# A change to a kernel

A Trainium2 kernel in raw Bass. Each change is traced through the code before it is run; then its result is given, and at the end why.

## The inputs

From the reference program:

~~~python
kernel_name = 'mk_recurrent_d1_jaxref_r4_871e61'
~~~

The reference program's inputs, by name, type and shape:

~~~text
L0_attn_x: float32 [4, 2048, 256]
L0_attn_Wq: float32 [256, 256]
L0_attn_bq: float32 [256]
L0_attn_lnq_g: float32 [256]
L0_attn_lnq_b: float32 [256]
L0_attn_Wk: float32 [256, 256]
L0_attn_bk: float32 [256]
L0_attn_lnk_g: float32 [256]
L0_attn_lnk_b: float32 [256]
L0_attn_Wv: float32 [256, 256]
L0_attn_bv: float32 [256]
L0_attn_lnv_g: float32 [256]
L0_attn_lnv_b: float32 [256]
L0_attn_Wphi_q: float32 [256, 256]
L0_attn_bphi_q: float32 [256]
L0_attn_Wphi_k: float32 [256, 256]
L0_attn_bphi_k: float32 [256]
L0_attn_lna_g: float32 [256]
L0_attn_lna_b: float32 [256]
L0_attn_W1: float32 [256, 1024]
L0_attn_b1: float32 [1024]
L0_attn_W2: float32 [1024, 256]
L0_attn_b2: float32 [256]
L0_attn_gamma: float32 []
L0_attn_conv_w: float32 [256, 16, 5]
L0_attn_conv_b: float32 [256]
L0_ffn_ln1_weight: float32 [256]
L0_ffn_ln1_bias: float32 [256]
L0_ffn_ln2_weight: float32 [256]
L0_ffn_ln2_bias: float32 [256]
L0_ffn_qkv_weight: float32 [384, 256]
L0_ffn_proj_weight: float32 [256, 256]
L0_ffn_router_weight: float32 [16, 256]
L0_ffn_moe_w1: float32 [16, 512, 256]
L0_ffn_moe_w2: float32 [16, 256, 512]
~~~

## The kernel

This version passes the check below. Parts that the changes do not touch are left out, as marked.

~~~python
from contextlib import ExitStack
import concourse.bass as bass
from concourse import mybir
F32 = mybir.dt.float32
F32R = mybir.dt.float32r
BF16 = mybir.dt.bfloat16
I32 = mybir.dt.int32
U32 = mybir.dt.uint32
ALU = mybir.AluOpType
ACT = mybir.ActivationFunctionType
AX_X = mybir.AxisListType.X
P = 128
S, NB, E = 4, 2048, 256
HALVES = E // P
T = S * NB
TILES = T // P
BT = NB // P
H, D = 16, 16
KVH, REP = 4, 4
QKV = E + 2 * KVH * D
MLP = 1024
NX, FFN = 16, 512
# ... lines 23 to 25 left out
EPS = 1e-5
# ... lines 27 to 29 left out
class Step:
    def __init__(self, half, odd):
        self.half, self.odd, self.n = half, odd, half * 2 + odd
    def back(self, lag):
        turn = self.odd - lag
        return Step(self.half + turn // 2, turn % 2)
def turns(eng, count, lag, body, reach):
    lead = (reach + 1) // 2
    for t in range(2 * lead):
        body(Step(t // 2, t % 2))
    with eng.Fori(lead, count // 2) as half:
        body(Step(half, 0))
        body(Step(half, 1))
    for t in range(count, count + lag):
        body(Step(t // 2, t % 2))
def exists(step, count):
    return not isinstance(step.n, int) or 0 <= step.n < count
def later(step, k):
    return not isinstance(step.n, int) or step.n >= k
def hold(eng, sem, value, passed):
    eng.wait_ge(sem, value)
    if not isinstance(value, int):
        eng.sem_inc(passed, 1)
class Chain:
    def __init__(self, eng, sem, base=0, passed=None):
        self.eng, self.sem, self.base, self.passed, self.done = eng, sem, base, passed, 0
    def __call__(self, ins, held=None):
        ins.then_inc(self.sem, 1)
        self.done += 1
        value = self.base + self.done
        if self.passed or held:
            hold(self.eng, self.sem, value, self.passed or held)
        else:
            self.eng.wait_ge(self.sem, value)
    def also(self, ins):
        ins.then_inc(self.sem, 1)
        self.done += 1
# ... lines 67 to 75 left out
        mm = pe.matmul(dst, lo, mhi, start=False, stop=end)
    return mm
def build(nc, a, out):
    nc.disable_value_cache = True
    ctx = ExitStack()
    with ctx:
        def sb(name, shape, dt=F32, into=ctx):
            return into.enter_context(nc.sbuf_tensor(name, shape, dt))
# ... lines 84 to 91 stand in the diff
        buf_d = nc.dram_tensor("buf_d", (SLOTS, E), F32).ap()
        h2_d = nc.dram_tensor("h2_d", (SLOTS + P, E), F32).ap()
        ident = sb("ident", [P, P])
# ... lines 95 to 100 left out
        neg_half = sb("neg_half", [P, 4])
        ln1w, ln1b = sb("ln1w", [P, HALVES]), sb("ln1b", [P, HALVES])
        ln2w, ln2b = sb("ln2w", [P, HALVES]), sb("ln2b", [P, HALVES])
# ... lines 104 to 119 left out
        front_only = ExitStack()
        tri = sb("tri", [P, P], BF16, into=front_only)
        ones_b = sb("ones_b", [P, P], BF16, into=front_only)
# ... lines 123 to 131 stand in the diff
        zero_row, zero_fill = sem("zero_row"), sem("zero_fill")
        with ExitStack() as own:
# ... lines 134 to 137 left out
            brow_lo = sb("brow_lo", [1, ROWS], F32R, own)
            brow_hi = sb("brow_hi", [1, ROWS], F32R, own)
# ... lines 140 to 146 stand in the diff
                sem("sums_made"), sem("rows_split"), sem("row_two"))
# ... lines 148 to 153 stand in the diff
                def _(pool):
                    pool.memset(wconv[:], 0.0).then_inc(conv_blank, 1)
# ... lines 156 to 163 stand in the diff
                    step(pool.memset(one_col[:], 1.0))
                    step(pool.affine_select(out=ident[:], in_=ident[:], compare_op=ALU.is_equal, fill=0.0,
# ... lines 166 to 194 left out
                @block.sync
# ... lines 196 to 202 stand in the diff
                    load(wphi[:, 0], a["Wphi_q"].rearrange("(j p) n -> p j n", p=P))
                    load(wphi[:, 1], a["Wphi_k"].rearrange("(j p) n -> p j n", p=P))
                    load(w1[:], a["W1"].rearrange("(j p) n -> p j n", p=P))
# ... lines 206 to 214 left out
                    for g in range(H):
                        c = D * (g % 8)
                        sp.dma_start(wconv[c:c + D, g // 8, :, c:c + D], a["conv_t"][g]).then_inc(conv_in, 16)
# ... lines 218 to 226 left out
                def _(act):
                    def load(dst, name):
                        with nc.allow_non_contiguous_dma(reason="vectors down the partitions"):
                            act.dma_start(dst, col(a[name])).then_inc(loaded, 16)
                    for dst, name in ((ln1w[:], "ln1_weight"), (ln1b[:], "ln1_bias"), (ln2w[:], "ln2_weight"),
# ... lines 232 to 234 left out
                                      (b1c[:], "b1")):
# ... lines 236 to 241 stand in the diff
                    act.wait_ge(sums_made, 1)
                    for j in range(HALVES):
                        step(act.activation(w1[:, j], w1[:, j], ACT.Copy, scale=lna[:, 0, j:j + 1]))
# ... lines 245 to 255 stand in the diff
                                      start=j == 0, stop=j == 1)
                    for j in range(HALVES):
                        pe.matmul(bank[3][0:1, 0:E], lnk[:, 1, j:j + 1], wphi[:, 1, j], start=j == 0, stop=j == 1)
                    for n in range(MLP // P):
                        for j in range(HALVES):
# ... lines 261 to 266 stand in the diff
                    dve.wait_ge(loaded, 16 * LOADS)
                    dve.wait_ge(router_in, 16)
                    dve.wait_ge(masks_made, 1)
# ... lines 270 to 275 stand in the diff
                    step(dve.tensor_tensor(phiq_bias[:], bank[2][:, 0:HALVES], bphi[:, 0], ALU.add))
                    step(dve.tensor_tensor(brow[:, ROW_PHIK:ROW_PHIK + E], bank[3][0:1, 0:E], extra[:, 0:E], ALU.add))
                    step(dve.tensor_tensor(b1c[:], bank[4][:, 0:MLP // P], b1c[:], ALU.add))
# ... lines 279 to 287 stand in the diff
                    dve.wait_ge(wa_high, 1)
                    dve.tensor_tensor(wa_s[1][:], wa[:], wa_s[0][:], ALU.subtract).then_inc(wa_high, 1)
                    dve.wait_ge(act_step, 4)
# ... lines 291 to 305 stand in the diff
            score = sb("score", [P, S, H, S], F32, own)
            shifted = sb("shifted", [P, S, H, S], F32, own)
            prob = sb("prob", [P, S, H, S], F32, own)
            top = sb("top", [P, S * H], F32, own)
            total = sb("total", [P, S * H], F32, own)
            attt = sb("attt", [P, HALVES, S * P], F32, own)
            after = [sb(f"after{p}", [P, S, E], F32, own) for p in range(2)]
            stats2 = sb("stats2", [P, S, 6], F32, own)
# ... lines 314 to 320 stand in the diff
            xn1_made = sem("xn1_made")
            xn_turned, xnt_made = sem("xn_turned"), sem("xnt_made")
            qkv_done, qkv_even, qkv_odd = sem("qkv_done"), sem("qkv_even"), sem("qkv_odd")
            mha_step, score_ready, exp_done, prob_made = sem("mha_step"), sem("score_ready"), sem("exp_done"), sem("prob_made")
# ... lines 325 to 335 stand in the diff
            def sums_of(s):
                return bank[6 + s // 2][:, s % 2 * E:(s % 2 + 1) * E]
            with nc.Block() as block:
                @block.sync
                def _(sp):
                    def turn(t):
                        if exists(t, BT):
                            if later(t, 2):
                                sp.wait_ge(xn_made, t.n * S - S)
                            sp.dma_start(x[t.odd][:], rows_of(a["x"], t)).then_inc(x_in[t.odd], 16)
# ... lines 346 to 348 left out
                        if exists(t, BT):
                            sp.wait_ge(after_made, t.n * 2 + 2)
                            sp.dma_start(rows_of(after_d, t), after[t.odd][:]).then_inc(after_out[t.odd], 16)
                            sp.wait_ge(ln2_made, t.n * S + S)
                            sp.dma_start(rows_of(ln2_d, t), ln2[t.odd][:]).then_inc(ln2_out[t.odd], 16)
# ... lines 354 to 356 left out
                    sp.wait_ge(zero_fill, 16 * NX)
                @block.gpsimd
                def _(pool):
                    def inverse_root(out_, var, eps, step, tmp):
                        step(pool.tensor_scalar(tmp, var, eps, None, ALU.add))
                        step(pool.tensor_tensor(out_, tmp, neg_half[:, 0:S], ALU.pow))
                    def turn(t0):
                        t = t0
                        if exists(t, BT):
# ... lines 366 to 379 stand in the diff
                            hold(pool, a_mv, t.n * S + S, pool_passed)
                            step = Chain(pool, a_norm, t.n * A_NORM, pool_passed)
# ... lines 382 to 458 stand in the diff
                            act.wait_ge(a_mv, t.n * S + S)
                            if later(t, 2):
                                act.wait_ge(after_out[t.odd], t.half * 16)
                            for k in range(2):
                                act.activation(after[t.odd][:, 2 * k:2 * k + 2].rearrange("p s e -> p (s e)"), bank[6 + k][:],
                                               ACT.Copy).then_inc(after_made, 1)
# ... lines 465 to 467 left out
                        t = t0.back(2)
                        if exists(t, BT):
# ... lines 470 to 480 stand in the diff
                        for j in range(HALVES):
                            for s in range(S):
# ... lines 483 to 505 stand in the diff
                            if later(t, 1):
                                pe.wait_ge(attt_made, t.n * 2)
                            pe.wait_ge(weighed_made, t.n * 7 + 7)
                            for j in range(HALVES):
                                for i, (s, u) in enumerate(PAIRS):
                                    part = early[t.odd][:, i] if i < 3 else weighed[:, i - 3]
# ... lines 512 to 517 stand in the diff
                                    mm = pe.matmul(bank[6 + s // 2][:, s % 2 * E:(s % 2 + 1) * E], attt[:, j, s * P:(s + 1) * P],
# ... lines 519 to 559 stand in the diff
                    dve.wait_ge(masked_out, 1)
# ... lines 561 to 568 left out
                    def front_stats(t):
                        dve.wait_ge(x_in[t.odd], t.half * 16 + 16)
                        moments([x[t.odd][:, s] for s in range(S)], stats, mv[t.odd], x_stats, x_mv, t)
                    def residual(t):
                        dve.wait_ge(proj_done, t.n * 2 + 2)
# ... lines 574 to 580 stand in the diff
                        dve.wait_ge(qkv_odd, t.n * 2 + 2)
                        step = Chain(dve, mha_step, t.n * MHA)
                        if later(t, 1):
                            dve.wait_ge(mha_step, t.n * MHA)
                        for i, (s, u) in enumerate(PAIRS):
                            key = q[:, u, E:E + KVH * D].rearrange("p (g d) -> p g d", d=D).unsqueeze(2).to_broadcast((P, KVH, REP, D))
                            mul = dve.tensor_tensor(prod[:, i].rearrange("p (g r d) -> p g r d", r=REP, d=D),
                                                    q[:, s, 0:E].rearrange("p (g r d) -> p g r d", r=REP, d=D), key, ALU.mult)
                        step(mul)
                        return step
                    def scores(t, step):
                        for s in range(S):
                            first = PAIRS.index((s, 0))
                            red = dve.tensor_reduce(score[:, s, :, 0:s + 1].rearrange("p h u -> p u h"),
                                                    prod[:, first:first + s + 1].rearrange("p u (h d) -> p u h d", d=D), AX_X, ALU.add)
                        step(red)
                        step(dve.tensor_reduce(top[:], score[:].rearrange("p s h u -> p (s h) u"), AX_X, ALU.max))
                        dve.tensor_tensor(shifted[:].rearrange("p s h u -> p (s h) u"), score[:].rearrange("p s h u -> p (s h) u"),
                                          top[:].unsqueeze(2).to_broadcast((P, S * H, S)), ALU.subtract).then_inc(score_ready, 1)
                    def weigh(t, step):
                        dve.wait_ge(exp_done, t.n + 1)
                        flat = prob[:].rearrange("p s h u -> p (s h) u")
                        step(dve.tensor_reduce(total[:], flat, AX_X, ALU.add))
                        step(dve.reciprocal(total[:], total[:]))
                        dve.tensor_tensor(flat, flat, total[:].unsqueeze(2).to_broadcast((P, S * H, S)), ALU.mult).then_inc(prob_made, 1)
                        dve.wait_ge(prob_made, t.n + 1)
# ... lines 607 to 613 stand in the diff
                                prob[:, s, :, u].rearrange("p (g r) -> p g r", r=REP).unsqueeze(3).to_broadcast((P, KVH, REP, D)),
# ... lines 615 to 637 stand in the diff
            chosen = sb("chosen", [P, TILES, NX], BF16, own)
            counts = sb("counts", [TILES, NX], F32, own)
            before = sb("before", [TILES, TILES, NX], BF16, own)
# ... lines 641 to 655 left out
            with nc.Block() as block:
# ... lines 657 to 671 left out
                def _(act):
                    act.wait_ge(route_step, SHIFTED)
                    act.activation(odds[:], logit, ACT.Exp).then_inc(odds_made, 1)
                    act.wait_ge(route_step, SECOND + 1)
                    act.activation(second[:], second[:], ACT.Exp).then_inc(second_made, 1)
# ... lines 677 to 737 left out
            sem("conv_done"), sem("c_stats"), sem("c_mv"), sem("c_norm"), sem("an_made"), sem("res_step"))
# ... lines 739 to 745 stand in the diff
        F_CHUNKS = MLP // P
# ... lines 747 to 759 left out
        def attend(first, scatters):
# ... lines 761 to 763 left out
            with ExitStack() as mem:
# ... lines 765 to 847 left out
                with nc.Block() as block:
                    @block.sync
                    def _(sp):
# ... lines 851 to 857 left out
                        def load_tile(job):
                            p = job % 2
                            if job >= 2:
                                sp.wait_ge(scattered[p], 32 * (rounds(job) - 1))
                            sp.dma_start(lt[p][:], tile(ln2_d, job)).then_inc(lt_in[p], 16)
# ... lines 863 to 924 left out
                    def _(pool):
                        pool.memset(vn[:, :, :, P:P + 1].rearrange("p i j c -> p (i j) c"), 1.0).then_inc(vn_ones, 1)
                        def inverse_root(n, mv_, step):
                            width = n[0].shape[-1]
                            step.also(pool.tensor_scalar(n[3], mv_[0], -1.0, None, ALU.mult))
                            step(pool.tensor_scalar(n[2], mv_[1], EPS, None, ALU.add))
                            step(pool.tensor_tensor(n[0], n[2], neg_half[:, 0:width], ALU.pow))
                            step(pool.tensor_tensor(n[1], n[3], n[0], ALU.mult))
# ... lines 933 to 936 left out
                        def scatter(job):
                            p = job % 2
                            pool.wait_ge(lt_in[p], 16 * rounds(job))
                            for k in range(2):
                                pool.indirect_dma_start(buf_d, bass.IndirectOffsetOnAxis(to_row[:, job, k:k + 1], axis=0),
                                                        lt[p][:], None, bounds_check=SLOTS - 1,
                                                        oob_is_err=False).then_inc(scattered[p], 16)
# ... lines 944 to 992 left out
                    def _(act):
                        def silu(job):
                            act.wait_ge(job_mixed, job + 1)
                            act.activation(picked[job % RING][:, 1], picked[job % RING][:, 0], ACT.Tanh, scale=0.5).then_inc(job_silu, 1)
                        def norm_x(b, i):
# ... lines 998 to 1000 left out
                            act.activation(xnb[:, i], xa[g % 2][:, k], ACT.Identity,
                                           bias=xnorm[g % 2][:, 1, k:k + 1], scale=xnorm[g % 2][:, 0, k:k + 1]).then_inc(axn_made, 1)
# ... lines 1003 to 1006 left out
                        def first_loop(b, i):
                            if i < BT:
# ... lines 1009 to 1013 left out
                                act.activation(xtile[i % 2][0].rearrange("p j c -> p (j c)"), bank[X_BANK][:, 0:E], ACT.Copy).then_inc(xt_high, 1)
# ... lines 1015 to 1019 left out
                            if 0 <= k < BT:
# ... lines 1021 to 1026 left out
                                for r in range(3):
# ... lines 1028 to 1032 left out
                                    act.activation(dst, src, ACT.Identity, bias=n[:, 1, r:r + 1],
                                                   scale=n[:, 0, r:r + 1]).then_inc(qkvn_made, 1)
# ... lines 1035 to 1046 left out
                        def phi_q(b, g):
                            act.wait_ge(phiq_done, b * (2 * GROUPS) + 2 * g + 2)
                            for j in range(HALVES):
                                act.activation(tq[:, j, g * GROUP * P:(g + 1) * GROUP * P], bank[PHI_BANKS[g][j]][:], ACT.Tanh,
                                               bias=phiq_bias[:, j:j + 1]).then_inc(tq_made, 1)
# ... lines 1052 to 1621 left out
~~~

## The check

Each version is built for the chip and then run in the instruction-level simulator with its race detector on. The run must end, and the outputs must be finite and agree with the reference within bounds. A version can fail by a data race, a semaphore race, a deadlock, NaN or inf, wrong values, a read of memory that it has not written, or a refusal by the build. The simulator fills memory that was never written with NaN and refuses most reads of bytes that still belong to an earlier tile. The race detector takes semaphore waits and drains, with what follows from them, as order. Queue order serves between TensorE's matmuls and transposes, except in the row-tile case below; on another engine it does not order a compute instruction's write after an earlier compute instruction's read, whatever the distance. It also counts as data races, when nothing orders them, two engines on one PSUM bank and 32-partition quadrant, reads included; two matmuls from different row tiles of one tiling mode into one bank and quadrant; and two Pool instructions in which different Q7 cores both read or both write the same 16 partitions, the cores being counted from each operand's start partition. A wait on an engine's compute instruction covers its earlier compute instructions. Most reads of SBUF or PSUM bytes last written under another tensor's name are refused, padding included.

## Change 1, to the kernel above

~~~diff
--- before.py
+++ after.py
@@ -84,8 +84,7 @@
         def sem(name):
             return ctx.enter_context(nc.semaphore(name))
         bank = [ctx.enter_context(nc.psum_tensor(f"bank{i}", [P, 512], F32)) for i in range(8)]
-        dve_passed, pool_passed, pe_passed, sp_passed, act_passed = (
-            sem("dve_passed"), sem("pool_passed"), sem("pe_passed"), sem("sp_passed"), sem("act_passed"))
+        dve_passed, pool_passed = sem("dve_passed"), sem("pool_passed")
         ln2_d = nc.dram_tensor("ln2_d", (T, E), F32).ap()
         after_d = nc.dram_tensor("after_d", (T, E), F32).ap()
         s_d = nc.dram_tensor("s_d", (T, E), F32).ap()
@@ -123,9 +122,10 @@
         earlier = sb("earlier", [TILES, TILES], BF16, into=front_only)
         rank_e = sb("rank_e", [P, NX], into=front_only)
         one_col = sb("one_col", [P, 1], into=front_only)
-        wqkv = sb("wqkv", [P, HALVES, QKV], into=front_only)
+        wqkv = sb("wqkv", [P, HALVES, QKV + NX], into=front_only)
         wproj = sb("wproj", [P, HALVES, E], into=front_only)
-        wrouter = sb("wrouter", [P, HALVES, P], into=front_only)
+        wrouter = sb("wrouter", [P, HALVES, NX], into=front_only)
+        wproj_router = sb("wproj_router", [P, HALVES, NX], into=front_only)
         router_bias = sb("router_bias", [P, NX], into=front_only)
         logits = sb("logits", [P, S, BT, NX], into=front_only)
         zeros = sb("zeros", [P, CAP // P, E], into=front_only)
@@ -140,7 +140,8 @@
             extra = sb("extra", [1, 4 * E], F32, own)
             gamma = sb("gamma", [P, 1], F32, own)
             ones_f = sb("ones_f", [P, P], F32, own)
-            bcast = sb("bcast", [P, 2, HALVES, P], F32, own)
+            bcast = sb("bcast", [P, 3, HALVES, P], F32, own)
+            wproj_t = sb("wproj_t", [P, HALVES, E], F32, own)
             masks_made, loaded, pool_step = sem("masks_made"), sem("loaded"), sem("pool_step")
             conv_blank, conv_in = sem("conv_blank"), sem("conv_in")
             sums_made, rows_split, row_two = (
@@ -148,6 +149,8 @@
             act_step, w1_split, wa_high = sem("act_step"), sem("w1_split"), sem("wa_high")
             zeroed, phi_zero, router_in = sem("zeroed"), sem("phi_zero"), sem("router_in")
             setup_step, rows_blank = sem("setup_step"), sem("rows_blank")
+            wproj_turned, wproj_t_made, router_middled, wproj_routed = (
+                sem("wproj_turned"), sem("wproj_t_made"), sem("router_middled"), sem("wproj_routed"))
             LOADS = 33
             with nc.Block() as block:
                 @block.gpsimd
@@ -156,8 +159,7 @@
                     pool.memset(brow2[:].bitcast(F32), 0.0).then_inc(rows_blank, 1)
                     pool.memset(zeros[:], 0.0).then_inc(zeroed, 1)
                     step = Chain(pool, pool_step)
-                    step(pool.memset(wrouter[:], 0.0))
-                    pool.dma_start(wrouter[:, :, 0:NX], a["router_t"].rearrange("(j p) n -> p j n", p=P)).then_inc(router_in, 16)
+                    pool.dma_start(wrouter[:], a["router_t"].rearrange("(j p) n -> p j n", p=P)).then_inc(router_in, 16)
                     for t in (ident, diag, headmask, headmask_t, tri, earlier, ones_f, ones_b):
                         step(pool.memset(t[:], 1.0))
                     step(pool.memset(neg_half[:], -0.5))
@@ -196,7 +198,7 @@
                 def _(sp):
                     def load(dst, src):
                         sp.dma_start(dst, src).then_inc(loaded, 16)
-                    load(wqkv[:], a["qkv_t"].rearrange("(j p) n -> p j n", p=P))
+                    load(wqkv[:, :, 0:QKV], a["qkv_t"].rearrange("(j p) n -> p j n", p=P))
                     load(wproj[:], a["proj_t"].rearrange("(j p) n -> p j n", p=P))
                     for i, name in enumerate(("Wq", "Wk", "Wv")):
                         load(wa[:, :, i * E:(i + 1) * E], a[name].rearrange("(j p) n -> p j n", p=P))
@@ -236,6 +238,8 @@
                         load(dst, name)
                     act.wait_ge(loaded, 16 * LOADS)
                     act.activation(phik_zero[:], bphi[:, 1], ACT.Tanh).then_inc(phi_zero, 1)
+                    act.wait_ge(wproj_turned, 1)
+                    act.activation(wproj_t[:].rearrange("p c m -> p (c m)"), bank[5][:], ACT.Copy).then_inc(wproj_t_made, 1)
                     step = Chain(act, act_step)
                     step(act.activation(w2_s[0][:], w2[:], ACT.Copy))
                     act.activation(wa_s[0][:], wa[:], ACT.Copy).then_inc(wa_high, 1)
@@ -245,11 +249,16 @@
                     step(act.activation(w1_s[0][:], w1[:], ACT.Copy))
                 @block.tensor
                 def _(pe):
-                    pe.wait_ge(setup_step, 5)
+                    pe.wait_ge(setup_step, 7)
+                    for c in range(HALVES):
+                        for m in range(HALVES):
+                            mm = pe.transpose(bank[5][:, c * E + m * P:c * E + (m + 1) * P], wproj[:, m, c * P:(c + 1) * P], ident[:])
+                    mm.then_inc(wproj_turned, 1)
                     for j in range(HALVES):
-                        pe.matmul(bank[0][:, 0:QKV], bcast[:, 0, j], wqkv[:, j], start=j == 0, stop=j == 1)
-                    for j in range(HALVES):
-                        pe.matmul(bank[1][:, 0:P], bcast[:, 1, j], wrouter[:, j], start=j == 0, stop=j == 1)
+                        pe.matmul(bank[0][:, 0:QKV], bcast[:, 0, j], wqkv[:, j, 0:QKV], start=j == 0, stop=j == 1)
+                    for k in range(2):
+                        for j in range(HALVES):
+                            pe.matmul(bank[1][:, k * NX:(k + 1) * NX], bcast[:, 1 + k, j], wrouter[:, j], start=j == 0, stop=j == 1)
                     for n in range(HALVES):
                         for j in range(HALVES):
                             pe.matmul(bank[2][:, n:n + 1], wphi[:, 0, j, n * P:(n + 1) * P], lnq[:, 1, j:j + 1],
@@ -261,6 +270,13 @@
                             last = pe.matmul(bank[4][:, n:n + 1], w1[:, j, n * P:(n + 1) * P], lna[:, 1, j:j + 1],
                                              start=j == 0, stop=j == 1)
                     last.then_inc(sums_made, 1)
+                    pe.wait_ge(wproj_t_made, 1)
+                    pe.wait_ge(router_middled, HALVES)
+                    for m in range(HALVES):
+                        for c in range(HALVES):
+                            mm = pe.matmul(bank[6][:, m * NX:(m + 1) * NX], wproj_t[:, c, m * P:(m + 1) * P], wqkv[:, c, QKV:QKV + NX],
+                                           start=c == 0, stop=c == 1)
+                    mm.then_inc(wproj_routed, 1)
                 @block.vector
                 def _(dve):
                     step = Chain(dve, setup_step)
@@ -270,6 +286,7 @@
                     for j in range(HALVES):
                         step(dve.tensor_scalar(bcast[:, 0, j], ones_f[:], ln1b[:, j:j + 1], ln1w[:, j:j + 1], ALU.mult, ALU.subtract))
                         step(dve.tensor_scalar(bcast[:, 1, j], ones_f[:], ln2b[:, j:j + 1], None, ALU.mult))
+                        step(dve.tensor_scalar(bcast[:, 2, j], ones_f[:], ln2w[:, j:j + 1], None, ALU.mult))
                     step(dve.tensor_copy(one_rows[:], ones_f[:]))
                     dve.wait_ge(sums_made, 1)
                     step(dve.tensor_copy(router_bias[:], bank[1][:, 0:NX]))
@@ -279,9 +296,11 @@
                     step(dve.tensor_scalar(brow[:, ROW_CONV:ROW_CONV + E], extra[:, E:2 * E], gamma[0:1, 0:1], None, ALU.mult))
                     step(dve.tensor_tensor(brow[:, ROW_OUT:ROW_OUT + E], extra[:, 2 * E:3 * E], extra[:, 3 * E:4 * E], ALU.add))
                     for j in range(HALVES):
-                        for w, g in ((wqkv, ln1w), (wrouter, ln2w)):
-                            step(dve.tensor_scalar(w[:, j], w[:, j], g[:, j:j + 1], None, ALU.mult))
-                        step(dve.scalar_tensor_tensor(wqkv[:, j], bank[0][:, 0:QKV], 1.0 / E, wqkv[:, j], ALU.mult, ALU.add))
+                        step(dve.tensor_scalar(wrouter[:, j], wrouter[:, j], ln2w[:, j:j + 1], None, ALU.mult))
+                        dve.scalar_tensor_tensor(wqkv[:, j, QKV:QKV + NX], bank[1][:, NX:2 * NX], -1.0 / E, wrouter[:, j],
+                                                 ALU.mult, ALU.add).then_inc(router_middled, 1)
+                        step(dve.tensor_scalar(wqkv[:, j, 0:QKV], wqkv[:, j, 0:QKV], ln1w[:, j:j + 1], None, ALU.mult))
+                        step(dve.scalar_tensor_tensor(wqkv[:, j, 0:QKV], bank[0][:, 0:QKV], 1.0 / E, wqkv[:, j, 0:QKV], ALU.mult, ALU.add))
                     dve.tensor_copy(brow_hi[:], brow[:]).then_inc(rows_split, 1)
                     dve.wait_ge(rows_split, 1)
                     dve.tensor_tensor(brow_lo[:], brow[:], brow_hi[:], ALU.subtract).then_inc(rows_split, 1)
@@ -291,15 +310,17 @@
                     dve.tensor_tensor(w1_s[1][:], w1[:], w1_s[0][:], ALU.subtract).then_inc(w1_split, 1)
                     dve.wait_ge(phi_zero, 1)
                     step(dve.tensor_scalar(phik_zero[:], phik_zero[:], 1.0, None, ALU.add))
+                    dve.wait_ge(wproj_routed, 1)
+                    step(dve.tensor_copy(wproj_router[:].rearrange("p m n -> p (m n)"), bank[6][:, 0:HALVES * NX]))
         with ExitStack() as own:
             x = [sb(f"x{p}", [P, S, E], F32, own) for p in range(2)]
             xn = [sb(f"xn{p}", [P, S, E], F32, own) for p in range(2)]
             stats = sb("stats", [P, S, 6], F32, own)
             mv = [sb(f"mv{p}", [P, S, 2], F32, own) for p in range(2)]
-            norm = [sb(f"norm{p}", [P, 8, S], F32, own) for p in range(2)]
+            norm = [sb(f"norm{p}", [P, 10, S], F32, own) for p in range(2)]
             xn1 = sb("xn_twice", [P, S, E], F32, own)
             xnt = sb("xnt", [P, HALVES, S * P], F32, own)
-            qkv = [sb(f"qkv{p}", [P, S, QKV], F32, own) for p in range(2)]
+            qkv = [sb(f"qkv{p}", [P, S, QKV + NX], F32, own) for p in range(2)]
             prod = sb("prod", [P, 10, E], F32, own)
             weighed = sb("weighed", [P, 7, E], F32, own)
             early = [sb(f"early{p}", [P, 3, E], F32, own) for p in range(2)]
@@ -314,7 +335,9 @@
             mv2 = [sb(f"mv2{p}", [P, S, 2], F32, own) for p in range(2)]
             norm2 = [sb(f"norm2{p}", [P, 4, S], F32, own) for p in range(2)]
             ln2 = [sb(f"ln2{p}", [P, S, E], F32, own) for p in range(2)]
-            ln2t = sb("ln2t", [P, HALVES, S * P], F32, own)
+            own_logit = [sb(f"own_logit{p}", [P, S, NX], F32, own) for p in range(2)]
+            att_logit = sb("att_logit", [P, S, NX], F32, own)
+            both_logit = sb("both_logit", [P, S, NX], F32, own)
             PAIRS = [(s, t) for s in range(S) for t in range(s + 1)]
             x_in = [sem("x_in0"), sem("x_in1")]
             x_stats, x_mv, x_norm, xn_made = sem("x_stats"), sem("x_mv"), sem("x_norm"), sem("xn_made")
@@ -325,11 +348,11 @@
             weighed_made = sem("weighed_made")
             att_turned, attt_made, proj_done, after_made = sem("att_turned"), sem("attt_made"), sem("proj_done"), sem("after_made")
             a_stats, a_mv, a_norm, ln2_made = sem("a_stats"), sem("a_mv"), sem("a_norm"), sem("ln2_made")
-            ln2_turned, ln2t_made, router_done = sem("ln2_turned"), sem("ln2t_made"), sem("router_done")
-            xn_used, logit_made = sem("xn_used"), sem("logit_made")
+            own_logit_made, att_logit_made, router_done = sem("own_logit_made"), sem("att_logit_made"), sem("router_done")
+            xn_used, logit_step = sem("xn_used"), sem("logit_step")
             ln2_out, after_out = [sem("ln2_out0"), sem("ln2_out1")], [sem("after_out0"), sem("after_out1")]
             masked_out = sem("masked_out")
-            X_NORM, A_NORM = 8, 4
+            X_NORM, A_NORM, LOGIT = 10, 4, 2
             MHA = 6
             def rows_of(dram, step):
                 return dram.rearrange("(s b p) e -> p b s e", s=S, p=P)[:, bass.ds(step.n, 1)].rearrange("p b s e -> p (b s) e")
@@ -366,14 +389,32 @@
                             mean, var = mv[t.odd][:, :, 0], mv[t.odd][:, :, 1]
                             n = norm[t.odd]
                             hold(pool, x_mv, t.n * S + S, pool_passed)
+                            if later(t, 2):
+                                pool.wait_ge(own_logit_made, t.n - 1)
+                                pool.wait_ge(xn_made, t.n * S - S)
                             step = Chain(pool, x_norm, t.n * X_NORM, pool_passed)
-                            inverse_root(n[:, 0], var, EPS, step, n[:, 3])
-                            step(pool.tensor_tensor(n[:, 4], mean, n[:, 0], ALU.mult))
-                            step(pool.tensor_scalar(n[:, 1], n[:, 4], -1.0, None, ALU.mult))
-                            step(pool.tensor_tensor(n[:, 5], n[:, 0], n[:, 0], ALU.mult))
-                            step(pool.tensor_tensor(n[:, 6], n[:, 5], var, ALU.mult))
-                            inverse_root(n[:, 2], n[:, 6], EPS, step, n[:, 7])
+                            step(pool.tensor_scalar(n[:, 4], var, 1.0 + EPS, EPS * EPS, ALU.mult, ALU.add))
+                            step(pool.tensor_tensor(n[:, 2], n[:, 4], neg_half[:, 0:S], ALU.pow))
+                            step(pool.tensor_scalar(n[:, 5], mean, -1.0, None, ALU.mult))
+                            step(pool.tensor_tensor(n[:, 6], n[:, 5], n[:, 2], ALU.mult))
+                            step(pool.tensor_scalar(n[:, 3], n[:, 6], 1.0, None, ALU.add))
+                            inverse_root(n[:, 0], var, EPS, step, n[:, 7])
+                            step(pool.tensor_tensor(n[:, 1], n[:, 5], n[:, 0], ALU.mult))
+                            step(pool.tensor_tensor(n[:, 8], n[:, 4], n[:, 2], ALU.mult))
+                            step(pool.tensor_tensor(n[:, 9], n[:, 8], n[:, 0], ALU.mult))
                         t = t0.back(2)
+                        if exists(t, BT):
+                            pool.wait_ge(prob_made, t.n + 1)
+                            if later(t, 1):
+                                pool.wait_ge(att_turned, t.n * 2)
+                            for i, (s, u) in enumerate(PAIRS[3:]):
+                                value = qkv[t.odd][:, u, E + KVH * D:QKV].rearrange("p (g d) -> p g d", d=D)
+                                pool.tensor_tensor(
+                                    weighed[:, i].rearrange("p (g r d) -> p g r d", r=REP, d=D),
+                                    value.unsqueeze(2).to_broadcast((P, KVH, REP, D)),
+                                    prob[:, s, :, u].rearrange("p (g r) -> p g r", r=REP).unsqueeze(3).to_broadcast((P, KVH, REP, D)),
+                                    ALU.mult).then_inc(weighed_made, 1)
+                        t = t0.back(3)
                         if exists(t, BT):
                             mean, var = mv2[t.odd][:, :, 0], mv2[t.odd][:, :, 1]
                             n = norm2[t.odd]
@@ -382,77 +423,70 @@
                             inverse_root(n[:, 0], var, EPS, step, n[:, 2])
                             step(pool.tensor_tensor(n[:, 3], mean, n[:, 0], ALU.mult))
                             step(pool.tensor_scalar(n[:, 1], n[:, 3], -1.0, None, ALU.mult))
-                        t = t0.back(1)
-                        if exists(t, BT):
-                            pool.wait_ge(prob_made, t.n + 1)
-                            if later(t, 1):
-                                pool.wait_ge(att_turned, t.n * 2)
-                            for i, (s, u) in enumerate(PAIRS[3:]):
-                                value = qkv[t.odd][:, u, E + KVH * D:].rearrange("p (g d) -> p g d", d=D)
-                                pool.tensor_tensor(
-                                    weighed[:, i].rearrange("p (g r d) -> p g r d", r=REP, d=D),
-                                    value.unsqueeze(2).to_broadcast((P, KVH, REP, D)),
-                                    prob[:, s, :, u].rearrange("p (g r) -> p g r", r=REP).unsqueeze(3).to_broadcast((P, KVH, REP, D)),
-                                    ALU.mult).then_inc(weighed_made, 1)
-                    turns(pool, BT, 2, turn, 4)
+                            hold(pool, att_logit_made, t.n + 1, pool_passed)
+                            hold(pool, own_logit_made, t.n + 1, pool_passed)
+                            step = Chain(pool, logit_step, t.n * LOGIT, pool_passed)
+                            step(pool.tensor_tensor(both_logit[:], own_logit[t.odd][:], att_logit[:], ALU.add))
+                            step(pool.tensor_tensor(logits[:, :, bass.ds(t.n, 1), :].rearrange("p s b n -> p (s b) n"), both_logit[:],
+                                                    n[:, 0].unsqueeze(2).to_broadcast((P, S, NX)), ALU.mult))
+                        t = t0.back(2)
+                        if exists(t, BT):
+                            pool.wait_ge(x_norm, t.n * X_NORM + X_NORM)
+                            pool.tensor_tensor(own_logit[t.odd][:], qkv[t.odd][:, :, QKV:QKV + NX],
+                                               norm[t.odd][:, 9].unsqueeze(2).to_broadcast((P, S, NX)), ALU.mult).then_inc(own_logit_made, 1)
+                    turns(pool, BT, 3, turn, 5)
                 @block.scalar
                 def _(act):
                     def keep_qkv(t, s):
                         act.wait_ge(qkv_done, t.n * S + s + 1)
-                        act.activation(qkv[t.odd][:, s], bank[5 - s % 2][:, 0:QKV], ACT.Copy).then_inc(qkv_even, 1)
+                        act.activation(qkv[t.odd][:, s], bank[5 - s % 2][:, 0:QKV + NX], ACT.Copy).then_inc(qkv_even, 1)
                     def turn(t0):
-                        t = t0.back(3)
-                        if exists(t, BT):
-                            act.wait_ge(ln2_turned, t.n + 1)
+                        t = t0
+                        if exists(t, BT):
+                            act.wait_ge(x_norm, t.n * X_NORM + X_NORM)
+                            if later(t, 1):
+                                act.wait_ge(xn_turned, t.n)
+                            for s in range(S):
+                                act.activation(xn1[:, s], x[t.odd][:, s], ACT.Identity,
+                                               bias=norm[t.odd][:, 3, s:s + 1], scale=norm[t.odd][:, 2, s:s + 1]).then_inc(xn1_made, 1)
+                        t = t0.back(2)
+                        if exists(t, BT):
                             if later(t, 1):
                                 act.wait_ge(router_done, t.n)
-                            for j in range(HALVES):
-                                act.activation(ln2t[:, j], bank[j][:], ACT.Copy).then_inc(ln2t_made, 1)
-                        t = t0.back(2)
-                        if exists(t, BT):
-                            if later(t, 1):
-                                act.wait_ge(proj_done, t.n * 2)
                             for j in range(HALVES):
                                 act.wait_ge(att_turned, t.n * 2 + j + 1)
                                 act.activation(attt[:, j], bank[2 + j][:], ACT.Copy).then_inc(attt_made, 1)
                         t = t0
                         if exists(t, BT):
-                            act.wait_ge(x_norm, t.n * X_NORM + 4)
+                            act.wait_ge(xn_turned, t.n + 1)
+                            if later(t, 1):
+                                act.wait_ge(qkv_done, t.n * S)
+                            for j in range(HALVES):
+                                act.activation(xnt[:, j], bank[j][:], ACT.Copy).then_inc(xnt_made, 1)
+                        t = t0.back(1)
+                        if exists(t, BT):
+                            act.wait_ge(score_ready, t.n + 1)
+                            if later(t, 1):
+                                act.wait_ge(weighed_made, t.n * 7)
+                            act.activation(prob[:], shifted[:], ACT.Exp, scale=float(D) ** -0.5).then_inc(exp_done, 1)
+                        t = t0
+                        if exists(t, BT):
                             if later(t, 2):
                                 act.wait_ge(xn_used, t.n - 1)
                             for s in range(S):
                                 act.activation(xn[t.odd][:, s], x[t.odd][:, s], ACT.Identity,
                                                bias=norm[t.odd][:, 1, s:s + 1], scale=norm[t.odd][:, 0, s:s + 1]).then_inc(xn_made, 1)
-                            act.wait_ge(x_norm, t.n * X_NORM + X_NORM)
-                            act.wait_ge(xn_made, t.n * S + S)
+                        t = t0.back(2)
+                        if exists(t, BT):
+                            act.wait_ge(router_done, t.n + 1)
                             if later(t, 1):
-                                act.wait_ge(xn_turned, t.n)
-                            for s in range(S):
-                                act.activation(xn1[:, s], xn[t.odd][:, s], ACT.Identity, bias=one_col[:, 0:1],
-                                               scale=norm[t.odd][:, 2, s:s + 1]).then_inc(xn1_made, 1)
-                        t = t0.back(1)
-                        if exists(t, BT):
-                            act.wait_ge(score_ready, t.n + 1)
-                            if later(t, 1):
-                                act.wait_ge(weighed_made, t.n * 7)
-                            act.activation(prob[:], shifted[:], ACT.Exp, scale=float(D) ** -0.5).then_inc(exp_done, 1)
-                        t = t0
-                        if exists(t, BT):
-                            act.wait_ge(xn_turned, t.n + 1)
-                            if later(t, 1):
-                                act.wait_ge(qkv_done, t.n * S)
-                            for j in range(HALVES):
-                                act.activation(xnt[:, j], bank[j][:], ACT.Copy).then_inc(xnt_made, 1)
-                        t = t0.back(3)
-                        if exists(t, BT):
-                            act.wait_ge(router_done, t.n + 1)
-                            act.activation(logits[:, :, bass.ds(t.n, 1), :].rearrange("p s b n -> p (s b) n"),
-                                           bank[4][:].rearrange("p (s n) -> p s n", s=S)[:, :, 0:NX], ACT.Copy).then_inc(logit_made, 1)
+                                act.wait_ge(logit_step, t.n * LOGIT)
+                            act.activation(att_logit[:].rearrange("p s n -> p (s n)"), bank[4][:, 0:S * NX], ACT.Copy).then_inc(att_logit_made, 1)
                         t = t0
                         if exists(t, BT):
                             if later(t, 2):
                                 act.wait_ge(mha_step, t.n * MHA - MHA)
-                                act.wait_ge(weighed_made, t.n * 7 - 7)
+                                act.wait_ge(own_logit_made, t.n - 1)
                             keep_qkv(t, 0)
                         t = t0.back(2)
                         if exists(t, BT):
@@ -470,11 +504,10 @@
                             act.wait_ge(a_norm, t.n * A_NORM + A_NORM)
                             if later(t, 2):
                                 act.wait_ge(ln2_out[t.odd], t.half * 16)
-                                act.wait_ge(ln2_turned, t.n - 1)
                             for s in range(S):
                                 act.activation(ln2[t.odd][:, s], sums_of(s), ACT.Identity,
                                                bias=norm2[t.odd][:, 1, s:s + 1], scale=norm2[t.odd][:, 0, s:s + 1]).then_inc(ln2_made, 1)
-                    turns(act, BT, 3, turn, 5)
+                    turns(act, BT, 2, turn, 4)
                 @block.tensor
                 def _(pe):
                     def turned(src, banks, done):
@@ -483,23 +516,6 @@
                                 last = pe.transpose(banks[j][:, s * P:(s + 1) * P], src[:, s, j * P:(j + 1) * P], ident[:])
                         last.then_inc(done, 1)
                     def turn(t0):
-                        t = t0.back(2)
-                        if exists(t, BT):
-                            pe.wait_ge(xn_made, t.n * S + S)
-                            if later(t, 1):
-                                pe.wait_ge(ln2_made, t.n * S)
-                            for k in range(2):
-                                mm = pe.matmul(bank[6 + k][:], ident[:], xn[t.odd][:, 2 * k:2 * k + 2].rearrange("p s e -> p (s e)"),
-                                               start=True, stop=False)
-                            mm.then_inc(xn_used, 1)
-                        t = t0.back(3)
-                        if exists(t, BT):
-                            pe.wait_ge(ln2_made, t.n * S + S)
-                            if exists(t.back(-2), BT):
-                                pe.wait_ge(xnt_made, t.back(-2).n * 2 + 2)
-                            else:
-                                pe.wait_ge(xnt_made, BT * 2)
-                            turned(ln2[t.odd], bank[0:2], ln2_turned)
                         t = t0.back(2)
                         if exists(t, BT):
                             pe.wait_ge(mha_step, t.n * MHA + MHA)
@@ -512,6 +528,21 @@
                                     last = pe.matmul(bank[2 + j][:, s * P:(s + 1) * P], part[:, j * P:(j + 1) * P], ident[:],
                                                      start=u == 0, stop=u == s)
                                 last.then_inc(att_turned, 1)
+                            pe.wait_ge(xn_made, t.n * S + S)
+                            if later(t, 1):
+                                pe.wait_ge(ln2_made, t.n * S)
+                            for k in range(2):
+                                mm = pe.matmul(bank[6 + k][:], ident[:], xn[t.odd][:, 2 * k:2 * k + 2].rearrange("p s e -> p (s e)"),
+                                               start=True, stop=False)
+                            mm.then_inc(xn_used, 1)
+                        t = t0
+                        if exists(t, BT):
+                            pe.wait_ge(xn1_made, t.n * S + S)
+                            if later(t, 1):
+                                pe.wait_ge(xnt_made, t.n * 2)
+                            turned(xn1, bank[0:2], xn_turned)
+                        t = t0.back(2)
+                        if exists(t, BT):
                             for j in range(HALVES):
                                 pe.wait_ge(attt_made, t.n * 2 + j + 1)
                                 for s in range(S):
@@ -519,41 +550,28 @@
                                                    wproj[:, j], start=False, stop=s % 2 == 1 and j == 1)
                                     if s % 2 and j:
                                         mm.then_inc(proj_done, 1)
-                        t = t0
-                        if exists(t, BT):
-                            pe.wait_ge(xn1_made, t.n * S + S)
-                            if later(t, 3):
-                                pe.wait_ge(ln2t_made, t.n * 2 - 4)
+                            if exists(t.back(-1), BT):
+                                pe.wait_ge(qkv_odd, t.back(-1).n * 2 + 2)
                             if later(t, 1):
-                                pe.wait_ge(xnt_made, t.n * 2)
-                            turned(xn1, bank[0:2], xn_turned)
-                        t = t0.back(3)
-                        if exists(t, BT):
-                            pe.wait_ge(ln2t_made, t.n * 2 + 2)
-                            if exists(t.back(-2), BT):
-                                pe.wait_ge(qkv_odd, t.back(-2).n * 2 + 2)
-                            else:
-                                pe.wait_ge(qkv_odd, BT * 2)
-                            if later(t, 1):
-                                pe.wait_ge(logit_made, t.n)
+                                pe.wait_ge(att_logit_made, t.n)
                             for s in range(S):
                                 for j in range(HALVES):
-                                    mm = pe.matmul(bank[4][:, s * P:(s + 1) * P], ln2t[:, j, s * P:(s + 1) * P], wrouter[:, j],
+                                    mm = pe.matmul(bank[4][:, s * NX:(s + 1) * NX], attt[:, j, s * P:(s + 1) * P], wproj_router[:, j],
                                                    start=j == 0, stop=j == 1)
                             mm.then_inc(router_done, 1)
                         t = t0
                         if exists(t, BT):
                             pe.wait_ge(xnt_made, t.n * 2 + 2)
                             for s in range(S):
-                                if s == 1 and later(t, 3):
-                                    pe.wait_ge(logit_made, t.n - 2)
+                                if s == 1 and later(t, 2):
+                                    pe.wait_ge(att_logit_made, t.n - 1)
                                 if s >= 2 or later(t, 1):
                                     pe.wait_ge(qkv_odd if s % 2 else qkv_even, t.n * 2 + s // 2)
                                 for j in range(HALVES):
-                                    mm = pe.matmul(bank[5 - s % 2][:, 0:QKV], xnt[:, j, s * P:(s + 1) * P], wqkv[:, j],
+                                    mm = pe.matmul(bank[5 - s % 2][:, 0:QKV + NX], xnt[:, j, s * P:(s + 1) * P], wqkv[:, j],
                                                    start=j == 0, stop=j == 1)
                                 mm.then_inc(qkv_done, 1)
-                    turns(pe, BT, 3, turn, 5)
+                    turns(pe, BT, 2, turn, 4)
                 @block.vector
                 def _(dve):
                     dve.memset(score[:], -1e30).then_inc(masked_out, 1)
@@ -574,7 +592,7 @@
                         moments([sums_of(s) for s in range(S)], stats2, mv2[t.odd], a_stats, a_mv, t)
                     def keep_qkv(t, s):
                         dve.wait_ge(qkv_done, t.n * S + s + 1)
-                        dve.tensor_copy(qkv[t.odd][:, s], bank[5 - s % 2][:, 0:QKV]).then_inc(qkv_odd, 1)
+                        dve.tensor_copy(qkv[t.odd][:, s], bank[5 - s % 2][:, 0:QKV + NX]).then_inc(qkv_odd, 1)
                     def products(t):
                         q = qkv[t.odd]
                         dve.wait_ge(qkv_even, t.n * 2 + 2)
@@ -607,7 +625,7 @@
                         if later(t, 2):
                             dve.wait_ge(att_turned, t.n * 2 - 2)
                         for i, (s, u) in enumerate(PAIRS[:3]):
-                            value = qkv[t.odd][:, u, E + KVH * D:].rearrange("p (g d) -> p g d", d=D)
+                            value = qkv[t.odd][:, u, E + KVH * D:QKV].rearrange("p (g d) -> p g d", d=D)
                             mul = dve.tensor_tensor(
                                 early[t.odd][:, i].rearrange("p (g r d) -> p g r d", r=REP, d=D),
                                 value.unsqueeze(2).to_broadcast((P, KVH, REP, D)),
@@ -615,23 +633,24 @@
                                 ALU.mult)
                         step(mul)
                     def turn(t0):
+                        t = t0.back(2)
+                        if exists(t, BT):
+                            keep_qkv(t, 3)
+                            mha = products(t)
+                            scores(t, mha)
                         if exists(t0, BT):
                             front_stats(t0)
-                        if exists(t0.back(1), BT):
-                            keep_qkv(t0.back(1), 3)
-                        if exists(t0.back(1), BT):
-                            mha = products(t0.back(1))
-                        if exists(t0.back(1), BT):
-                            scores(t0.back(1), mha)
-                        if exists(t0.back(2), BT):
-                            residual(t0.back(2))
-                        if exists(t0.back(1), BT):
-                            weigh(t0.back(1), mha)
+                        if exists(t, BT):
+                            weigh(t, mha)
                             assert mha.done == MHA, mha.done
-                        if exists(t0, BT):
-                            if later(t0, 2):
-                                dve.wait_ge(weighed_made, t0.n * 7 - 7)
-                            keep_qkv(t0, 1)
+                        if exists(t0.back(3), BT):
+                            residual(t0.back(3))
+                        t = t0.back(1)
+                        if exists(t, BT):
+                            if later(t, 2):
+                                dve.wait_ge(weighed_made, t.n * 7 - 7)
+                                dve.wait_ge(own_logit_made, t.n - 1)
+                            keep_qkv(t, 1)
                     turns(dve, BT, 3, turn, 5)
         with ExitStack() as own:
             hot = [sb(f"hot{k}", [P, TILES, NX], F32, own) for k in range(2)]
@@ -739,7 +758,7 @@
         an_turned, ant_made, up_done, gel_made, down_done, s_made = (
             sem("an_turned"), sem("ant_made"), sem("up_done"), sem("gel_made"), sem("down_done"), sem("s_made"))
         s_out = [sem("s_out0"), sem("s_out1")]
-        lt_in, scattered, where_made = [sem("lt_in0"), sem("lt_in1")], [sem("scattered0"), sem("scattered1")], sem("where_made")
+        lt_in, scattered = [sem("lt_in0"), sem("lt_in1")], [sem("scattered0"), sem("scattered1")]
         ant_high, gel_split = sem("ant_high"), sem("gel_split")
         vn_ones = sem("vn_ones")
         ends_zero = sem("ends_zero")
~~~

### Trace

1. Hunks in order.
- Semaphores: `pe_passed`, `sp_passed`, `act_passed`, `ln2_turned`, `ln2t_made`, `logit_made` and `where_made` go. `wproj_turned`, `wproj_t_made`, `router_middled`, `wproj_routed`, `own_logit_made`, `att_logit_made` and `logit_step` come.
- Buffers: `wqkv` and `qkv` gain NX columns. `wrouter` shrinks to NX columns. `wproj_router`, `wproj_t`, `own_logit`, `att_logit` and `both_logit` are new, `ln2t` goes, and `norm` has 10 rows.
- Setup: PE transposes `wproj` into bank 5, ACT copies it out, DVE builds the centred router columns, and PE forms `wproj_router` in bank 6.
- Pool turn: norms, `weighed` at lag 2, second norm and logits at lag 3, `own_logit` at lag 2. `X_NORM` becomes 10.
- ACT, PE and DVE turns are reordered; lag is 2 for ACT and PE, 3 for DVE and Pool.

2. Setup, the PE start. PE waits `setup_step` 7. Does DVE reach 7 before it waits on PE? For each j it now steps three `bcast` writes, so 6, and `step(dve.tensor_copy(one_rows[:], ones_f[:]))` makes 7, before `dve.wait_ge(sums_made, 1)`. The count agrees. DVE had waited `loaded` and `masks_made`, so `wproj` and `ident` are in place for the transposes.

3. Setup, cycles. ACT waits `wproj_turned`, which PE raises with its first work, then raises `wproj_t_made`. DVE raises `router_middled` twice after `sums_made`, and PE waits 2 only after raising `sums_made`. DVE waits `wproj_routed` last. No engine waits for something behind its own wait here. Bank 5 is read by ACT after `wproj_turned`, and nothing in this block writes it afterwards. Bank 1 columns 16 to 31 are read by DVE after `sums_made`; PE's later writes go to bank 6.

4. Setup, operands. The new `scalar_tensor_tensor` reads one PSUM tensor, `bank[1]`, and one SBUF tensor, which respects the PSUM page's limit of one PSUM input. Its second input `wrouter[:, j]` was written by a chained step. PE reads `wqkv[:, c, QKV:QKV + NX]` after `router_middled` 2, and that slice is written for both j by then. A qkv matmul of 384 + 16 = 400 columns fits the 512 of one bank. Nothing here fails.

5. Space. The second block loses `ln2t` (4096 bytes per partition) and gains 512 for `qkv`, 768 for the logit tiles and 64 for `norm`, so it shrinks. The setup block grows by 3 KiB plus small pieces. The total cannot be formed from the printed lines.

6. Removed names. Whether left-out lines still use `act_passed` or `where_made` is not visible; no printed line does.

7. The loops. With BT = 16, Pool calls `turns(pool, BT, 3, turn, 5)`: lead is 3, turns 0 to 5 are unrolled, Fori covers 6 to 15, the tail 16 to 18. `back(2)` on Step(1, 0) gives turn = -2, half = 0, odd = 0, so n = 0. ACT and PE, with lag 2 and reach 4, unroll turns 0 to 3.

8. Pool turn T in program order: norm of T, `weighed` of T-2, second norm and logits of T-3, then `own_logit` of T-2. Question: which waits does the norm of T place in front of the others? The new ones are `pool.wait_ge(own_logit_made, t.n - 1)` and `pool.wait_ge(xn_made, t.n * S - S)` under `if later(t, 2)`. The purpose is clear: row 9 of `norm[t.odd]` is read by the `own_logit` of T-2, and the new norm overwrites it.

9. By hand. T = 0: `later` is false, the norm runs 10 chained steps, `x_norm` is 10, and lags 2 and 3 do not exist. T = 1: likewise, `x_norm` is 20. T = 2: `later(t, 2)` holds, so Pool waits for `own_logit_made` to reach 2 - 1 = 1.

10. Who raises it? The only increment is `.then_inc(own_logit_made, 1)` on the `own_logit` product, under `t = t0.back(2)` at the end of Pool's own turn. For n = 0 that is turn 2, behind the wait just met. Turns 0 and 1 skip it, because n is -2 and -1 and `exists` is false. The semaphore is therefore 0 when the wait is reached. Does another engine raise it? ACT and DVE only wait on it. Could Pool pass the wait? Bass puts the wait in Pool's own instruction stream, and the Trainium skill's PSUM page calls the GpSimd queue strict FIFO. The wait can never be met.

11. Do the others reach that point, or does something fail earlier? DVE takes the stats of tiles 0 and 1. ACT turn 0 makes `xn1`, `xnt` and `xn` of tile 0 and keeps its qkv parts, and DVE turn 1 keeps part 1. In turn 2 DVE keeps part 3 of tile 0, which lets PE's qkv of tile 1 proceed, and forms `score_ready` 1. ACT turn 1 then does the Exp of tile 0. Next DVE takes the stats of tile 2: sync loads it once `xn_made` is 4, and ACT turn 0 gives that. Pool thus gets `x_mv` 12 and stands at `own_logit_made` 1.

12. The spread of the stop. PE turn 2 waits `weighed_made` 7, and the Pool products of tile 0 are behind the stuck wait. ACT turn 2 waits `x_norm` 30, also behind it. DVE soon waits on results of these. No engine can free Pool.

13. Races before the stop. ACT reads `norm` rows 0 to 3 after `x_norm` reaches `X_NORM`. PE rewrites banks 0 and 1 after `xnt_made`. Banks 4 and 5 are reused after `qkv_even` and `qkv_odd`. The router group in bank 4 is never reached. The lines inside `moments` are left out, so the reuse of `mv` is not judged.

14. Weighing. The setup traces clean, and the early turns show no unordered access in printed lines. The Pool wait at turn 2 is certain on every schedule, since its sole increment follows it on the same queue. A hidden race or a stale removed name is only possible. The forecast is a hang in the front block, on Pool's third turn.

Verdict before the run: it deadlocks (chance of passing: 3 in 100).

### Result

The version deadlocked.

~~~text
DeadlockException: Deadlock detected!
simulate(): machine quiescent with 46 timeline(s) still parked — deadlock:
  core 0 I-1355: parked on SemWait { wait: SyncWait { sync_type: semaphore, id: 128, ant_name: Some("x_norm"), wait_mode: sem_ge_imm, wait_value: Some(30), wait_reg: None }, receive_overhead_ns: 4 }
  core 0 I-1847: parked on SemWait { wait: SyncWait { sync_type: semaphore, id: 140, ant_name: Some("weighed_made"), wait_mode: sem_ge_imm, wait_value: Some(7), wait_reg: None }, receive_overhead_ns: 29 }
  core 0 I-2572: parked on SemWait { wait: SyncWait { sync_type: semaphore, id: 138, ant_name: Some("exp_done"), wait_mode: sem_ge_imm, wait_value: Some(2), wait_reg: None }, receive_overhead_ns: 7 }
[cut]
~~~

## Trying a fix

Steps 9 and 10 found the fault: Pool stands at `own_logit_made` 1, a line absent before the cut. Step 12 matches the printed ones: ACT waits `x_norm` 30, PE `weighed_made` 7; DVE's `exp_done` 2 is `weigh` of tile 1, behind ACT. The norm must follow `own_logit` of T-2.

~~~diff
--- before.py
+++ after.py
@@ -384,6 +384,5 @@
                         step(pool.tensor_scalar(tmp, var, eps, None, ALU.add))
                         step(pool.tensor_tensor(out_, tmp, neg_half[:, 0:S], ALU.pow))
-                    def turn(t0):
-                        t = t0
+                    def front_norm(t):
                         if exists(t, BT):
                             mean, var = mv[t.odd][:, :, 0], mv[t.odd][:, :, 1]
@@ -403,4 +402,5 @@
                             step(pool.tensor_tensor(n[:, 8], n[:, 4], n[:, 2], ALU.mult))
                             step(pool.tensor_tensor(n[:, 9], n[:, 8], n[:, 0], ALU.mult))
+                    def turn(t0):
                         t = t0.back(2)
                         if exists(t, BT):
@@ -435,4 +435,5 @@
                             pool.tensor_tensor(own_logit[t.odd][:], qkv[t.odd][:, :, QKV:QKV + NX],
                                                norm[t.odd][:, 9].unsqueeze(2).to_broadcast((P, S, NX)), ALU.mult).then_inc(own_logit_made, 1)
+                        front_norm(t0)
                     turns(pool, BT, 3, turn, 5)
                 @block.scalar
~~~

At turn 2 `own_logit` of tile 0 now precedes the wait for 1, and row 9 stays guarded. The work ahead of norm T needs DVE's turn T and ACT's turn T-1, neither of which needs norm T, so no new cycle appears. `own_logit` still follows `weighed`, which guards `qkv`. Counts and space are unchanged. Left-out lines, or a race or wrong logits beyond turn 2 that the hang hid, remain the risk. Chance of passing: 73 in 100.

The patched version passed the check.

The run confirms that, with `front_norm(t0)` last, the hang is gone and outputs pass, though the patched version was not run on a chip. It cures the fault and keeps every wait. It gives up a norm placed before the turn's other Pool work, now queued even behind the logits, which the fault did not require. Another place, which was not run, is `own_logit` right after `weighed`, then the norm, ahead of the second norm.

## Why change 1 failed

The deciding rule is in the code: an engine's stream must not hold a wait ahead of the only increment that can meet it. Before the change the Pool norm had no row 9 to guard and waited for nothing that Pool raised later in its turn. A chip would hang too: the Trainium skill's page on debugging hangs lists unsatisfiable semaphore waits as a cause.

The trace in hindsight. The forecast of a hang on Pool's third turn was right. Step 10 decided it, and step 12 foresaw where ACT and PE would park.

Step 5 is false in "768 for the logit tiles": two `own_logit` tiles take 512 bytes and `att_logit` and `both_logit` 256 each, 1024 in all. The block still shrinks, by 4096 - 512 - 1024 - 64 = 2496. Its "plus small pieces" is false too: `bcast` and `wproj_t` add 3072, and `front_only` falls by 640.

Step 11's "keeps its qkv parts" leans partly on left-out ACT lines. Step 6's doubt about removed names is settled, since the program was built and simulated; so is step 5's open space total. The passing run of the patched version also bears out step 14: no hidden race or wrong value lay behind the hang.

To carry over. When a reuse wait is added in a software-pipelined turn and the same engine alone raises that semaphore, compare wait and increment in program order on the first trip where the guard is true: the needed count must come from an earlier turn or an earlier line of the same turn. Where another engine raises it, check that its increment does not itself depend on work behind the wait.
